# A change to a kernel

A Trainium2 kernel in raw Bass. Each change is traced through the code before it is run; then its result is given, and at the end why.

## The inputs

From the reference program:

~~~python
kernel_name = 'mk_perceiver_d2_seqx_r4_950e23'
~~~

The reference program's inputs, by name, type and shape:

~~~text
x: float32 [8, 64, 512]
ctx_512: float32 [8, 1601, 128]
L0_xattn_Wq: float32 [512, 512]
L0_xattn_Wkv_expand: float32 [1024, 128]
L0_xattn_Wout: float32 [512, 512]
L0_attn_w_qkv: float32 [512, 1536]
L0_attn_w_proj: float32 [512, 512]
L0_ffn_Wg: float32 [2, 512, 8]
L0_ffn_bg: float32 [2, 8]
L0_ffn_Wup: float32 [6, 512, 256]
L0_ffn_bup: float32 [6, 256]
L0_ffn_Wsw: float32 [6, 256, 256]
L0_ffn_bsw: float32 [6, 256]
L0_ffn_Wdn: float32 [6, 256, 512]
L0_ffn_bdn: float32 [6, 512]
L0_ffn_Wsu: float32 [512, 512]
L0_ffn_bsu: float32 [512]
L0_ffn_Wsa: float32 [256, 256]
L0_ffn_bsa: float32 [256]
L0_ffn_Wsd: float32 [512, 512]
L0_ffn_bsd: float32 [512]
L1_xattn_Wq: float32 [2048, 512]
L1_xattn_w_kc_q: float32 [16, 128, 384]
L1_xattn_w_kc_kv: float32 [16, 128, 128]
L1_xattn_W_qr: float32 [16, 384, 64]
L1_xattn_W_kr: float32 [16, 128, 64]
L1_xattn_Wo: float32 [512, 2048]
L1_attn_W_in: float32 [4384, 512]
L1_attn_conv_w: float32 [2304, 4]
L1_attn_conv_b: float32 [2304]
L1_attn_dt_bias: float32 [32]
L1_attn_A_log: float32 [32]
L1_attn_D_param: float32 [32]
L1_attn_norm_w: float32 [2048]
L1_attn_W_out: float32 [512, 2048]
L1_ffn_gate_w: float32 [512, 8]
L1_ffn_Wg: float32 [8, 512, 256]
L1_ffn_Wu: float32 [8, 512, 256]
L1_ffn_Wd: float32 [8, 256, 512]
L1_ffn_A: float32 [8, 512, 16]
L1_ffn_B: float32 [8, 16, 512]
~~~

## The kernel

This version passes the check below. Parts that the changes do not touch are left out, as marked.

~~~python
from contextlib import ExitStack
import numpy as np
import concourse.bass as bass
from concourse import mybir
F32 = mybir.dt.float32
F32R = mybir.dt.float32r
BF16 = mybir.dt.bfloat16
ALU = mybir.AluOpType
ACT = mybir.ActivationFunctionType
AX_X = mybir.AxisListType.X
P = 128
B, S, H = 8, 64, 512
T = B * S
FT = H // P
G = T // P
CTX, CD = 1601, 128
NH, HD = 16, 32
# ... lines 18 to 21 left out
XH, XQ, XR = 16, 384, 64
QT = XQ // P
KT = 13
LASTK = CTX - (KT - 1) * P
MH, MP, MN = 32, 64, 128
INNER = MH * MP
IT = INNER // P
CONV_K = 4
LORA = 16
MASKED = -1e30
CHUNK = 8 * P
def stream_plan():
    half = CHUNK // 2
# ... lines 35 to 43 left out
def plan_starts():
    starts, n = {}, 0
    for stage, widths, reps in stream_plan():
        starts.setdefault(stage, n)
        n += len(widths) * reps
    starts["end"] = n
    return starts
def offsets(fields):
    at, found = 0, {}
    for name, width in fields:
        found[name] = (at, width)
# ... lines 55 to 61 stand in the diff
    ("c_gate", 2 * FT * NE), ("c_gate_bias", 2 * NE), ("c_up_bias", NE * 2), ("c_sw_bias", NE * 2),
    ("c_down_bias", H), ("f_gate", FT * NE), ("dt_w", FT * MH), ("dt_bias", MH), ("a_log", MH),
    ("conv_w", (IT + 2) * CONV_K), ("conv_b", IT + 2), ("skip", IT), ("norm_w", IT)])
def shape_constants():
    c = np.zeros((P, CONSTANT_COLS), np.float32)
    def put(name, a):
        first, width = CONSTANTS[name]
        c[:a.shape[0], first:first + width] = a.reshape(a.shape[0], width)
    i = np.arange(P)
    same = i[:, None] // S == i[None, :] // S
    put("ident", np.eye(P, dtype=np.float32))
    put("mean", np.full((P, P), 1.0 / H, np.float32))
    rope = np.zeros((P, P), np.float32)
    rope[i[1::2], i[0::2]] = -1.0
# ... lines 76 to 82 stand in the diff
        inv = np.float32(1.0) / (10000.0 ** exponent).astype(np.float32)
        f = np.arange(n, dtype=np.float32)[:, None] * inv[None, :]
        return np.repeat(f, 2, axis=1)
    fb = np.tile(angles(S, HD).T, (HPT, 1))
    put("cos_b", np.cos(fb))
    put("sin_b", np.sin(fb))
    fq = angles(S, XQ).T
    sign_q = np.where(np.arange(XQ) < XQ // 2, -1.0, 1.0).astype(np.float32)[:, None]
    tiles = lambda a: a.reshape(QT, P, S).transpose(1, 0, 2)
# ... lines 92 to 101 left out
def lay_out(i):
    def tile(w, k, m):
        return w[k * P:(k + 1) * P, m * P:(m + 1) * P]
    def rows(a):
# ... lines 106 to 108 left out
        chunks.append(np.concatenate(tiles, axis=1))
# ... lines 110 to 180 left out
    widths = [w for _, body, reps in stream_plan() for _ in range(reps) for w in body]
# ... lines 182 to 184 left out
    def put(name, a):
        first, width = SMALLS[name]
        small[:a.shape[0], first:first + width] = a.reshape(a.shape[0], width)
# ... lines 188 to 212 left out
def perceiver_stack(nc, x_in, ctx_first, ctx_in, weights, small_in, constants_in, rope_k_in, x_out):
    starts = plan_starts()
    last_stage = LAST_STAGE
    with ExitStack() as held:
        def sb(name, shape, dt=F32, scope=None):
            return (scope or held).enter_context(nc.sbuf_tensor(name, shape, dt))
        def sem(name):
            return held.enter_context(nc.semaphore(name))
# ... lines 221 to 228 left out
        big = sb("big", [P, B * XH * S])
        psum = held.enter_context(nc.psum_tensor("psum", [P, 8, 512], F32))
        def bank(k):
            return psum[:, k, :]
        def by_batch(ap):
            return ap.rearrange("p (b s) -> p b s", s=S)
        def by_parity(ap, odd):
            return ap.rearrange("p (g e s) -> p g e s", e=2, s=S)[:, :, odd, :]
        def over_batches(ap):
            return ap.unsqueeze(1).broadcast_to([P, B, S])
        def constant(name, rows=P):
            first, width = CONSTANTS[name]
            return const[0:rows, first:first + width]
        def small_at(name, rows=P):
            first, width = SMALLS[name]
            return small[0:rows, first:first + width]
        ln_scope = ExitStack()
        xn = sb("xn", [P, 2, FT, T], F32R, ln_scope)
# ... lines 247 to 286 left out
        with ExitStack() as scope:
            conv_in = sb("conv_in", [P, 2, B, S + CONV_K - 1], F32, scope)
            conv_acc = sb("conv_acc", [P, 2, T], F32, scope)
# ... lines 290 to 310 stand in the diff
        ln_scope.close()
        with ExitStack() as scope:
            kv_t = sb("kv_t", [P, 2, 2, CTX + 1], F32R, scope)
# ... lines 314 to 321 left out
            sums = sb("sums", [P, 2, 2], F32, scope)
# ... lines 323 to 333 left out
        chunk_used = sem("chunk_used")
# ... lines 335 to 353 left out
        first, second = sem("first"), sem("second")
# ... lines 355 to 382 left out
        bc_done, conv_pad = sem("bc_done"), sem("conv_pad")
        conv_step, conv_silu = sem("conv_step"), sem("conv_silu")
        dt_done, dt_step, dt_exp, a_exp = sem("dt_done"), sem("dt_step"), sem("dt_exp"), sem("a_exp")
        g_done, g_masked = sem("g_done"), sem("g_masked")
# ... lines 387 to 394 stand in the diff
        block = held.enter_context(nc.Block())
        def chunk_regions():
            n = at = 0
            for stage, widths, reps in stream_plan():
                yield stage, n, at, widths, reps
                n += len(widths) * reps
                at += sum(widths) * P * reps
        def run_region(eng, region, step):
            _, n0, at0, widths, reps = region
# ... lines 404 to 408 left out
            first = 0
            if n0 == 0:
                for j, w in enumerate(widths):
                    step(j, 0, ats[j], j % 2, w)
                first = 1
# ... lines 414 to 427 left out
        def quarter_free(n):
            first = n - starts["C"]
# ... lines 430 to 433 left out
        def weight(slot, part, t, rows=P):
            return wpair[0:rows, slot, part, t * P:(t + 1) * P]
        @block.sync
        def _(sp):
# ... lines 438 to 447 left out
            for region in REGIONS:
# ... lines 449 to 452 left out
                if region[0] == "C":
                    for j in range(5 * NE):
                        n, at, half = region[1] + j, region[2] + P * (CHUNK // 2) * j, CHUNK // 2
# ... lines 456 to 471 left out
        def _(pool):
            def split(n, use, _, slot, width):
                pool.wait_ge(chunk_in[slot], 16 * (use - loads_before(region[1])) + 16)
                if not unslotted(n):
                    pool.wait_ge(chunk_used, n - 1)
                pool.sem_inc(pool_started, 1)
                pool.tensor_scalar(wpair[:, slot, 0, 0:width], landing[:, slot, 0:width], 1.0, 1.0,
                                   ALU.mult, ALU.mult).then_inc(chunk_high, 1)
                pool.wait_ge(chunk_high, n + 1)
                pool.tensor_tensor(wpair[:, slot, 1, 0:width], landing[:, slot, 0:width],
                                   wpair[:, slot, 0, 0:width].bitcast(F32), ALU.subtract
                                   ).then_inc(chunk_split, 1)
            def context_steps(b, buffer, reused):
                half = CD // 2
# ... lines 486 to 488 left out
                pool.tensor_tensor(kv_turn[:, :, half:CD], kv[:, :, 0:half], sin[:, :, half:CD],
                                   ALU.mult).then_inc(kv_step, 1)
                yield
                pool.wait_ge(kv_step, 3 * b + 1)
                pool.tensor_tensor(kv[:, :, :], kv[:, :, :], cos, ALU.mult).then_inc(kv_step, 1)
                yield
                pool.wait_ge(kv_step, 3 * b + 2)
                pool.tensor_tensor(kv[:, :, :], kv[:, :, :], kv_turn[:, :, :], ALU.add).then_inc(kv_step, 1)
# ... lines 497 to 501 left out
                pool.tensor_scalar(kv_pair[:, buffer, 0, :, :], kv[:, :, :], 1.0, 1.0, ALU.mult, ALU.mult
# ... lines 503 to 505 left out
                pool.tensor_tensor(kv_pair[:, buffer, 1, :, :], kv[:, :, :],
                                   kv_pair[:, buffer, 0, :, :].bitcast(F32), ALU.subtract
                                   ).then_inc(values_split, 1)
                yield
            def whole(steps):
# ... lines 511 to 522 stand in the diff
                pool.wait_ge(chunk_used, quarter_free(n))
                pool.sem_inc(pool_started, 1)
                pool.tensor_scalar(quarter_part(q, 0), quarter(landing, q), 1.0, 1.0, ALU.mult, ALU.mult
                                   ).then_inc(chunk_high, 1)
                pool.wait_ge(chunk_high, n + 1)
                pool.tensor_tensor(quarter_part(q, 1), quarter(landing, q), quarter_part(q, 0).bitcast(F32),
                                   ALU.subtract).then_inc(chunk_split, 1)
            for region in REGIONS:
                if region[0] == "C":
                    for j in range(5 * NE):
                        split_quarter(region[1] + j)
# ... lines 534 to 550 stand in the diff
                    continue
                _, n0, at0, widths, _ = region
                pool.wait_ge(tables_in, 16)
                steps = context_steps(0, 0, False)
                for part in range(5):
                    run_region(pool, ("D1", n0 + 6 * part, at0 + 3 * part * sum(widths) * P, widths, 3), split)
                    next(steps)
                run_region(pool, ("D1", n0 + 30, at0 + 15 * sum(widths) * P, widths, 1), split)
# ... lines 559 to 562 left out
        CB, DB, EB, FB = starts["C"], starts["D1"], starts["E"], starts["F"]
# ... lines 564 to 581 left out
        def context_groups(k, last):
# ... lines 583 to 585 left out
            before = [("exps", q) for q in range(3)] + order
# ... lines 587 to 592 left out
        def _(pe):
# ... lines 594 to 784 left out
            def two_tiles(n, slot, act, first_bank, signal, kts=FT, norm=None):
                chunk_ready(n)
                wide(slot, 0, act, bank(first_bank), kts, norm=norm).then_inc(signal, 1)
                wide(slot, kts, act, bank(first_bank + 1), kts).then_inc(chunk_used, 1)
# ... lines 789 to 1028 left out
            if runs("E"):
                layer_norm(4)
                chunk_ready(EB)
                wide(EB % 2, 0, xn, bank(0), norm=4).then_inc(bc_done, 1)
                wide(EB % 2, FT, xn, bank(1)).then_inc(chunk_used, 1)
                dt_w = small_at("dt_w").rearrange("p (k h) -> p k h", h=MH)
                for g in range(G):
                    for k in range(FT):
# ... lines 1037 to 1094 stand in the diff
                    n = E_OUT + c
                    chunk_ready(n)
                    pe.wait_ge(gh_low, 2 * c + 2)
                    for kk in range(2):
                        for m in range(FT):
                            mm = product(bank(4 + m), tile_of((E_OUT + j) % 2, FT * kk + m),
                                         lambda part, kk=kk: gated_pair[:, 2 * (j % 2) + kk, part, :],
                                         stop=last and kk == 1)
# ... lines 1103 to 1110 left out
            if runs("F"):
                layer_norm(5)
                chunk_ready(FB)
                wide(FB % 2, 0, xn, bank(7), norm=5).then_inc(chunk_used, 1)
# ... lines 1115 to 1140 left out
        def _(act):
# ... lines 1142 to 1163 left out
            def attention_exps(u):
                for pair in range(2):
                    heads = prob[:, u % 2, 2 * pair:2 * pair + 2, :, :].rearrange("p h c k -> p (h c k)")
# ... lines 1167 to 1254 left out
            if runs("D"):
# ... lines 1256 to 1287 left out
                def exps(i, k, r):
# ... lines 1289 to 1293 left out
                    for c in (2, 3):
                        at, width = ROW_CHUNKS[c]
                        act.activation(expo[:, buffer, r, at:at + width], bank(c)[:, 0:width], ACT.Exp,
                                       bias=neg_m[:, r:r + 1], accum_out=part_sum[:, buffer, r, c - 1:c]
                                       ).then_inc(exp_done, 1)
                def exp_t_in(i, k, q, k_bank):
                    act.wait_ge(exp_t, 7 * (8 * i + k) + q + 1)
                    rows, width = (P, 512) if q < 6 else (LASTK, 256)
                    act.copy(expo_t[0:rows, q % 4, 0, 0:width], bank(k_bank)[0:rows, 0:width]
                             ).then_inc(exp_t_high, 1)
                def units(i, last):
                    for k in range(8):
# ... lines 1306 to 1324 left out
                        after = (i, k + 1) if k < 7 else None if last else (i + 1, 0)
# ... lines 1326 to 1353 left out
                def latents_in(h, buffer):
# ... lines 1355 to 1358 left out
                    act.copy(lat_pair[:, buffer, 0, :], bank(buffer)).then_inc(lat_high, 1)
# ... lines 1360 to 1366 left out
                with act.Fori(1, XH // 2 - 1) as i:
# ... lines 1368 to 1370 left out
                for j in range(2):
                    latents_in(XH - 2 + j, j)
            if runs("E"):
# ... lines 1374 to 1430 stand in the diff
                act.activation(rstd[:, :], bank(3), ACT.Ln, bias=eps[:, 0:1], scale=H / INNER).then_inc(norm_log, 1)
                act.wait_ge(norm_log, 1)
                act.activation(rstd[:, :], rstd[:, :], ACT.Exp, scale=-0.5).then_inc(norm_inv, 1)
                with act.Fori(1, 4) as i:
# ... lines 1435 to 1437 left out
            if runs("F"):
                layer_norm(5)
                act.wait_ge(chunk_used, FB + 1)
                act.copy(lora_h[:, :], bank(7)).then_inc(lora_in, 1)
                gate_exps(2, 3)
                def expert_f(e):
                    expert = 2 * NE + e
                    act.wait_ge(mid_step, 4 * expert)
                    for m in range(2):
                        act.wait_ge(first, e + 1) if m == 0 else act.wait_ge(chunk_used, f_chunks(e)[0] + 1)
                        act.activation(act_o[:, m, :], bank(m), ACT.Silu).then_inc(silu_done, 1)
# ... lines 1449 to 1453 left out
        def _(dve):
            def low(out, value, high):
                return dve.tensor_tensor(out, value, high.bitcast(F32), ALU.subtract)
            def layer_norm(k):
                dve.wait_ge(ln_mean, k + 1)
                for f in range(FT):
                    dve.tensor_tensor(xc[:, f, :], x[:, f, :], bank(LN_BANKS[k][0]), ALU.subtract).then_inc(ln_centred, 1)
                dve.wait_ge(ln_rstd, k + 1)
                for f in range(FT + 1):
                    if f < FT:
                        dve.tensor_tensor(xc[:, f, :], xc[:, f, :], rstd[:, :], ALU.mult).then_inc(ln_normal, 1)
                    if f:
                        dve.wait_ge(ln_high, 4 * k + f)
                        low(xn[:, 1, f - 1, :], xc[:, f - 1, :], xn[:, 0, f - 1, :]).then_inc(ln_low, 1)
# ... lines 1468 to 1478 left out
            dve.tensor_copy(ident_b[:, :], constant("ident")).then_inc(setup, 1)
            dve.tensor_copy(mask_b[:, :, :], constant("causal").unsqueeze(1).broadcast_to([P, 4, S])).then_inc(setup, 1)
# ... lines 1481 to 1490 left out
            def rope(u):
# ... lines 1492 to 1697 left out
            if runs("D"):
# ... lines 1699 to 1757 left out
                        dve.tensor_scalar(diag[:, k % 2, r, :], constant("ident"), sums[:, 1, r:r + 1], float(H),
                                          ALU.mult, ALU.mult).then_inc(diagonal, 1)
                def exp_t_in(i, k, q, k_bank):
                    dve.wait_ge(exp_t_high, 7 * (8 * i + k) + q + 1)
                    rows, width = (P, 512) if q < 6 else (LASTK, 256)
                    low(expo_t[0:rows, q % 4, 1, 0:width], bank(k_bank)[0:rows, 0:width],
                        expo_t[0:rows, q % 4, 0, 0:width]).then_inc(exp_t_low, 1)
                def units(i, last):
                    for k in range(8):
# ... lines 1767 to 1792 left out
                        dve.tensor_tensor(big[:, bass.ds(256 * unit, 256)], out_c[:, :], bank(6)[:, 256:512],
                                          ALU.mult).then_inc(context_done, 1)
# ... lines 1795 to 1817 left out
                def latents_in(h, buffer):
                    dve.wait_ge(lat_high, h + 1)
                    low(lat_pair[:, buffer, 1, :], bank(buffer), lat_pair[:, buffer, 0, :]).then_inc(lat_low, 1)
                head_context(0, 0)
                head_context(1, 1)
                with dve.Fori(0, XH // 2 - 1) as i:
# ... lines 1824 to 1827 left out
                    latents_in(XH - 2 + j, j)
                for m in range(FT):
                    dve.wait_ge(d_out, m + 1) if m < FT - 1 else dve.wait_ge(chunk_used, D3B + XH + 1)
# ... lines 1831 to 1853 stand in the diff
                dt, a = heads(dt_s[:, 0, :]), heads(dt_s[:, 1, :])
                dve.wait_ge(dt_done, 1)
                dve.tensor_tensor(dt, heads(bank(2)[:, 0:G * MH]), small_at("dt_bias").unsqueeze(1).broadcast_to([P, G, MH]),
                                  ALU.add).then_inc(dt_step, 1)
                dve.wait_ge(dt_step, 1)
# ... lines 1859 to 1864 stand in the diff
                dve.tensor_tensor(dt_s[:, 0, :], dt_s[:, 1, :], dt_s[:, 4, :], ALU.add).then_inc(dt_step, 1)
                dve.wait_ge(dt_step, 4)
                dve.wait_ge(a_exp, 1)
                dve.scalar_tensor_tensor(out=a, in0=dt, scalar=-1.0, in1=exp_a[:, :].unsqueeze(1).broadcast_to([P, G, MH]),
# ... lines 1869 to 1936 stand in the diff
                dve.wait_ge(norm_inv, 1)
                for m in range(FT):
# ... lines 1939 to 1941 left out
                    dve.tensor_tensor(y_sum[:, m % 2, :], bank(4 + m), rstd[:, :], ALU.mult).then_inc(e_scaled, 1)
                    dve.wait_ge(e_scaled, m + 1)
                    dve.tensor_tensor(x[:, m, :], x[:, m, :], y_sum[:, m % 2, :], ALU.add).then_inc(x_ready, 1)
            if runs("F"):
# ... lines 1946 to 1950 left out
                dve.tensor_tensor(lora_w[:, :], lora_h[:, :], bank(4), ALU.mult).then_inc(lora_in, 1)
# ... lines 1952 to 1954 left out
                low(lora_pair[:, 1, :], lora_w[:, :], lora_pair[:, 0, :]).then_inc(lora_in, 1)
                def expert_f(e):
                    if not isinstance(e, int):
                        dve.wait_ge(second, 2 * NE + e + 1)
# ... lines 1959 to 1981 left out
~~~

## The check

Each version is built for the chip and then run in the instruction-level simulator with its race detector on. The run must end, and the outputs must be finite and agree with the reference within bounds. A version can fail by a data race, a semaphore race, a deadlock, NaN or inf, wrong values, a read of memory that it has not written, or a refusal by the build. The simulator fills memory that was never written with NaN and refuses most reads of bytes that still belong to an earlier tile.

## Change 1, to the kernel above

~~~diff
--- before.py
+++ after.py
@@ -55,7 +55,7 @@
         at += width
     return found, at
 CONSTANTS, CONSTANT_COLS = offsets([
-    ("ident", P), ("mean", P), ("rope", P), ("causal", S), ("upto", P), ("after", P),
+    ("ident", P), ("mean", P), ("rope", P), ("causal", S), ("upto", S), ("after", P),
     ("cos_b", S), ("sin_b", S), ("cos_q", QT * S), ("sin_q", QT * S),
     ("lower", NE * NE), ("select", NE * P), ("select_lora", P)])
 SMALLS, SMALL_COLS = offsets([
@@ -76,7 +76,7 @@
     rope[i[0::2], i[1::2]] = 1.0
     put("rope", rope)
     put("causal", np.where(np.arange(S)[None, :] <= i[:, None] % S, 0.0, MASKED).astype(np.float32))
-    put("upto", (same & (i[:, None] <= i[None, :])).astype(np.float32))
+    put("upto", (i[:, None] % S <= np.arange(S)[None, :]).astype(np.float32))
     put("after", (same & (i[:, None] > i[None, :])).astype(np.float32))
     def angles(n, dim):
         exponent = (np.arange(0, dim, 2, dtype=np.float32) / np.float32(dim)).astype(np.float64)
@@ -290,21 +290,19 @@
             bc_t = sb("bc_t", [P, 2, T], F32, scope)
             dt_s = sb("dt_s", [P, 5, G * MH], F32, scope)
             exp_a = sb("exp_a", [P, MH], F32, scope)
-            g_mask = sb("g_mask", [P, G, P], F32, scope)
+            g_mask = sb("g_mask", [P, G, S], F32, scope)
             xs_t = sb("xs_t", [P, 2, 2, T], F32, scope)
             silu_g = sb("silu_g", [P, 2, 2, T], F32, scope)
-            decay_in = sb("decay_in", [P, 2, G, 4, P], F32R, scope)
+            decay_in = sb("decay_in", [P, 2, 2, G, 4, S], F32R, scope)
             a_pair = sb("a_pair", [P, 2, G * MH], F32R, scope)
             after_r = sb("after_r", [P, P], F32R, scope)
-            decay = sb("decay", [P, G, 4, P], F32, scope)
-            mix = sb("mix", [P, G, 4, P], F32, scope)
+            mix = sb("mix", [P, G, 4, S], F32, scope)
             xdt = sb("xdt", [P, G, 4, MP], F32, scope)
             y_sum = sb("y_sum", [P, 2, T], F32, scope)
-            y_gated = sb("y_gated", [P, 2, T], F32, scope)
             y_sq = sb("y_sq", [P, 2, T], F32, scope)
             sq_sum = sb("sq_sum", [P, T], F32, scope)
-            gated_pair = decay_in[:, :, :, :, :].rearrange("p a g h t -> p (a g) (h t)").rearrange(
-                "p (k a) t -> p k a t", a=2)
+            gated_pair = decay_in[:, :, :, :, :, :].rearrange("p b a g h t -> p (b a g h t)").rearrange(
+                "p (k a t) -> p k a t", k=4, a=2)
         with ExitStack() as scope:
             ctx_pair = sb("ctx_pair", [P, 2, 2, T], F32R, scope)
             lat_pair = sb("lat_pair", [P, 2, 2, T], F32R, scope)
@@ -387,8 +385,9 @@
         xs_done, gate_done, xs_copied, gate_silu = sem("xs_done"), sem("gate_done"), sem("xs_copied"), sem("gate_silu")
         decay_low = sem("decay_low")
         decay_ready, decay_sum, decay_exp, mixed = sem("decay_ready"), sem("decay_sum"), sem("decay_exp"), sem("mixed")
-        xs_turned, xdt_ready = sem("xs_turned"), sem("xdt_ready")
-        y_done, y_step, y_squared = sem("y_done"), sem("y_step"), sem("y_squared")
+        xs_turned, xdt_ready, conv_last = sem("xs_turned"), sem("xdt_ready"), sem("conv_last")
+        y_done, y_added, y_gated = sem("y_done"), sem("y_added"), sem("y_gated")
+        y_squared, sq_added = sem("y_squared"), sem("sq_added")
         norm_sum, norm_log, norm_inv = sem("norm_sum"), sem("norm_log"), sem("norm_inv")
         gh_high, gh_low = sem("gh_high"), sem("gh_low")
         e_out, e_scaled = sem("e_out"), sem("e_scaled")
@@ -511,12 +510,23 @@
                 for _ in steps:
                     pass
             def decays_low(i):
-                upto = constant("upto").unsqueeze(1).broadcast_to([P, 4, P])
+                upto = constant("upto").unsqueeze(1).unsqueeze(1).broadcast_to([P, 2, 4, S])
                 a_low = a_pair[:, 1, :].bitcast(F32).rearrange("p (g h) -> p g h", h=MH)
-                for g in range(G):
-                    pool.tensor_tensor(decay_in[:, 1, g, :, :], upto,
-                                       a_low[:, g, bass.ds(4 * i, 4)].unsqueeze(2).broadcast_to([P, 4, P]), ALU.mult
-                                       ).then_inc(decay_low, 1)
+                if i >= 2:
+                    pool.wait_ge(decay_sum, 2 * i - 2)
+                for half in range(2):
+                    pool.tensor_tensor(decay_in[:, i % 2, 1, 2 * half:2 * half + 2, :, :], upto,
+                                       a_low[:, 2 * half:2 * half + 2, 4 * i:4 * i + 4].unsqueeze(3)
+                                       .broadcast_to([P, 2, 4, S]), ALU.mult).then_inc(decay_low, 1)
+            def squares_added(i):
+                for m in range(2):
+                    pool.wait_ge(y_squared, 2 * i + m + 1)
+                    if i or m:
+                        pool.wait_ge(sq_added, 2 * i + m)
+                        pool.tensor_tensor(sq_sum[:, :], sq_sum[:, :], y_sq[:, m, :], ALU.add).then_inc(sq_added, 1)
+                    else:
+                        pool.tensor_scalar(sq_sum[:, :], y_sq[:, m, :], 1.0, 1.0, ALU.mult, ALU.mult
+                                           ).then_inc(sq_added, 1)
             def split_quarter(n):
                 q = quarter_of(n)
                 pool.wait_ge(quarter_in[q], 16 * ((n - starts["C"]) // 4) + 16)
@@ -534,17 +544,21 @@
                     continue
                 if region[0] == "E" and region[1] == starts["E"] + 1:
                     _, n0, at0, widths, reps = region
-                    def split_chunk(i, j):
-                        split(n0 + 2 * i + j, (n0 + j) // 2 + i, at0, (n0 + j) % 2, widths[j])
-                    split_chunk(0, 0)
+                    def split_chunk(j):
+                        n = n0 + j
+                        split(n, n // 2, at0, n % 2, widths[j % 2])
+                    split_chunk(0)
+                    split_chunk(1)
                     pool.wait_ge(dt_step, 7)
                     decays_low(0)
-                    with pool.Fori(0, reps - 1) as i:
-                        split_chunk(i, 1)
-                        split(n0 + 2 + 2 * i, n0 // 2 + 1 + i, at0, n0 % 2, widths[0])
-                        pool.wait_ge(decay_sum, 4 * i + 4)
-                        decays_low(i + 1)
-                    split_chunk(reps - 1, 1)
+                    for i in range(1, reps):
+                        split_chunk(2 * i)
+                        decays_low(i)
+                        if i >= 2:
+                            squares_added(i - 2)
+                        split_chunk(2 * i + 1)
+                    squares_added(reps - 2)
+                    squares_added(reps - 1)
                     continue
                 if region[0] != "D1":
                     run_region(pool, region, split)
@@ -1037,58 +1051,72 @@
                         mm = pe.matmul(bank(2)[:, g * MH:(g + 1) * MH], xc[:, k, g * P:(g + 1) * P], dt_w[:, k, :],
                                        start=k == 0, stop=k == FT - 1)
                 mm.then_inc(dt_done, 1)
-                pe.wait_ge(conv_silu, 2)
-                for g in range(G):
-                    cols = slice(g * P, (g + 1) * P)
-                    mm = pe.matmul(bank(3)[:, cols], bc_t[:, 0, cols], bc_t[:, 1, cols], start=True, stop=True)
-                mm.then_inc(g_done, 1)
-                pe.wait_ge(dt_step, 1)
-                pe.wait_ge(g_masked, 1)
-                def mamba_outputs(i):
-                    pe.wait_ge(mixed, 4 * i + 4)
-                    for m in range(2):
-                        pe.wait_ge(xdt_ready, 2 * i + 2)
-                        for hh in range(2):
-                            for g in range(G):
-                                mm = pe.matmul(bank(4 + m)[hh * MP:(hh + 1) * MP, g * P:(g + 1) * P],
-                                               xdt[:, g, 2 * m + hh, :], mix[:, g, 2 * m + hh, :],
-                                               start=True, stop=True)
-                        mm.then_inc(y_done, 1)
-                def mamba_tiles(i, buffer, before):
-                    n = EB + 1 + 2 * i
-                    slot = (EB + 1) % 2
+                def state_scores():
+                    pe.wait_ge(conv_silu, 2)
+                    for g in range(G):
+                        for half in range(2):
+                            cols = slice((2 * g + half) * S, (2 * g + half + 1) * S)
+                            mm = pe.matmul(bank(3)[half * S:(half + 1) * S, g * S:(g + 1) * S], bc_t[:, 0, cols],
+                                           bc_t[:, 1, cols], start=True, stop=True)
+                    mm.then_inc(g_done, 1)
+                def inner_tiles(i):
                     pe.wait_ge(xs_copied, 2 * i + 2)
-                    two_tiles(n, slot, xn, 0, xs_done)
-                    for g in range(G):
-                        if g == 2 and before:
-                            mamba_outputs(i - 1)
-                        pe.wait_ge(decay_ready, 4 * i + g + 1)
-                        if g >= 2:
-                            pe.wait_ge(decay_exp, 4 * i + g - 1)
-                        pe.wait_ge(decay_low, 4 * i + g + 1)
+                    pe.wait_ge(conv_last, 2 * i + 2)
+                    two_tiles(EB + 1 + 2 * i, (EB + 1) % 2, xn, 0, xs_done)
+                def gate_tiles(i):
+                    if i:
+                        pe.wait_ge(gate_silu, 2 * i)
+                    else:
+                        pe.wait_ge(dt_step, 1)
+                    two_tiles(EB + 2 + 2 * i, EB % 2, xn, 2, gate_done)
+                def decay_sums(i):
+                    if i:
+                        pe.wait_ge(mixed, 2 * i)
+                    for half in range(2):
+                        pe.wait_ge(decay_ready, 2 * i + half + 1)
+                        pe.wait_ge(decay_low, 2 * i + half + 1)
                         for part in range(2):
-                            mm = pe.matmul(bank(6 + g % 2), after_r[:, :],
-                                           decay_in[:, part, g, :, :].rearrange("p h t -> p (h t)"),
-                                           start=part == 0, stop=part == 1)
+                            mm = pe.matmul(bank(6 + half), after_r[:, :],
+                                           decay_in[:, i % 2, part, 2 * half:2 * half + 2, :, :]
+                                           .rearrange("p g h t -> p (g h t)"), start=part == 0, stop=part == 1)
                         mm.then_inc(decay_sum, 1)
-                    if before:
-                        pe.wait_ge(gate_silu, 2 * i)
-                    two_tiles(n + 1, 1 - slot, xn, 2, gate_done)
+                def turn_inner(i):
                     pe.wait_ge(conv_silu, 2 * i + 4)
-                    if before:
-                        pe.wait_ge(y_step, 8 * i - 6)
+                    if i:
+                        pe.wait_ge(y_gated, 2 * i)
                     for m in range(2):
                         for g in range(G):
                             cols = slice(g * P, (g + 1) * P)
-                            mm = pe.transpose(bank(4 + m)[:, cols], xs_t[:, buffer, m, cols], constant("ident"))
+                            mm = pe.transpose(bank(4 + m)[:, cols], xs_t[:, i % 2, m, cols], constant("ident"))
                     mm.then_inc(xs_turned, 1)
-                for i in range(2):
-                    mamba_tiles(i, i, i > 0)
-                with pe.Fori(1, IT // 4) as i:
-                    for j in range(2):
-                        mamba_tiles(2 * i + j, j, True)
+                def mamba_outputs(i):
+                    pe.wait_ge(mixed, 2 * i + 2)
+                    pe.wait_ge(xdt_ready, 2 * i + 2)
+                    for m in range(2):
+                        for g in range(G):
+                            for hh in range(2):
+                                for half in range(2):
+                                    rows = slice(half * S, (half + 1) * S)
+                                    at = (G * m + g) * S
+                                    mm = pe.matmul(bank(4 + half)[hh * MP:(hh + 1) * MP, at:at + S],
+                                                   xdt[rows, g, 2 * m + hh, :], mix[rows, g, 2 * m + hh, :],
+                                                   start=True, stop=True)
+                    mm.then_inc(y_done, 1)
+                inner_tiles(0)
+                state_scores()
+                pe.wait_ge(g_masked, 1)
+                gate_tiles(0)
+                decay_sums(0)
+                turn_inner(0)
+                for i in range(1, IT // 2):
+                    inner_tiles(i)
+                    decay_sums(i)
+                    mamba_outputs(i - 1)
+                    gate_tiles(i)
+                    turn_inner(i)
                 mamba_outputs(IT // 2 - 1)
-                pe.wait_ge(y_step, 4 * IT)
+                pe.wait_ge(y_gated, IT)
+                pe.wait_ge(sq_added, IT)
                 pe.matmul(bank(3), constant("mean"), sq_sum[:, :], start=True, stop=True).then_inc(norm_sum, 1)
                 open_sums()
                 def output_chunk(c, j, last=False):
@@ -1374,57 +1402,69 @@
                 layer_norm(4)
                 act.activation(exp_a[:, :], small_at("a_log"), ACT.Exp).then_inc(a_exp, 1)
                 act.wait_ge(conv_pad, 1)
-                def conv_input(m, earlier):
-                    if earlier is not None:
-                        act.wait_ge(conv_step, earlier)
-                    act.copy(conv_in[:, m, :, CONV_K - 1:], by_batch(bank(m))).then_inc(xs_copied, 1)
-                act.wait_ge(bc_done, 1)
-                conv_input(0, None)
-                act.wait_ge(chunk_used, EB + 1)
-                conv_input(1, None)
+                conv_w, conv_b = small_at("conv_w"), small_at("conv_b")
+                def conv_inputs(v, first, second, tile):
+                    for m in range(2):
+                        act.wait_ge(*(first, second)[m])
+                        if v:
+                            act.wait_ge(conv_step, 6 * v + m - 1)
+                        act.copy(conv_in[:, m, :, CONV_K - 1:], by_batch(bank(m))).then_inc(xs_copied, 1)
+                        if v:
+                            act.wait_ge(conv_silu, 2 * v + m - 1)
+                        w = CONV_K * (tile + m) + CONV_K - 1
+                        act.activation(conv_acc[:, m, :], bank(m), ACT.Identity, bias=conv_b[:, tile + m:tile + m + 1],
+                                       scale=conv_w[:, w:w + 1]).then_inc(conv_last, 1)
+                conv_inputs(0, (bc_done, 1), (chunk_used, EB + 1), IT)
                 act.wait_ge(dt_step, 3)
                 act.activation(dt_s[:, 3, :], dt_s[:, 2, :], ACT.Exp).then_inc(dt_exp, 1)
                 act.wait_ge(dt_exp, 1)
                 act.activation(dt_s[:, 4, :], dt_s[:, 3, :], ACT.Ln, bias=1.0).then_inc(dt_exp, 1)
-                for m in range(2):
-                    act.wait_ge(conv_step, m + 7)
-                    act.activation(bc_t[:, m, :], conv_acc[:, m, :], ACT.Silu).then_inc(conv_silu, 1)
+                def conv_silus(v, out):
+                    for m in range(2):
+                        act.wait_ge(conv_step, 6 * v + m + 5)
+                        act.activation(out(m), conv_acc[:, m, :], ACT.Silu).then_inc(conv_silu, 1)
+                conv_silus(0, lambda m: bc_t[:, m, :])
+                def inner_in(i):
+                    conv_inputs(i + 1, (xs_done, i + 1), (chunk_used, EB + 2 + 2 * i), 2 * i)
+                def decay_exps(i):
+                    for half in range(2):
+                        act.wait_ge(decay_sum, 2 * i + half + 1)
+                        act.activation(bank(6 + half), bank(6 + half), ACT.Exp).then_inc(decay_exp, 1)
+                def inner_silus(i):
+                    if i >= 2:
+                        act.wait_ge(y_added, 4 * i - 4)
+                    conv_silus(i + 1, lambda m: xs_t[:, i % 2, m, :])
+                def gate_silus(i, m):
+                    if i >= 2:
+                        act.wait_ge(y_gated, 2 * i - 2)
+                    act.wait_ge(gate_done, i + 1) if m == 0 else act.wait_ge(chunk_used, EB + 3 + 2 * i)
+                    act.activation(silu_g[:, i % 2, m, :], bank(2 + m), ACT.Silu).then_inc(gate_silu, 1)
                 def squares(i):
                     for m in range(2):
-                        act.wait_ge(y_step, 8 * i + 3 + m)
-                        act.activation(y_sq[:, m, :], y_gated[:, m, :], ACT.Square).then_inc(y_squared, 1)
-                def mamba_tiles(i, buffer):
-                    n = EB + 1 + 2 * i
-                    for m in range(2):
-                        act.wait_ge(xs_done, i + 1) if m == 0 else act.wait_ge(chunk_used, n + 1)
-                        conv_input(m, 8 * i + m + 7)
-                    for g in range(G):
-                        act.wait_ge(decay_sum, 4 * i + g + 1)
-                        if not (isinstance(i, int) and i == 0):
-                            act.wait_ge(mixed, 4 * i + g - 3)
-                        act.activation(decay[:, g, :, :].rearrange("p h t -> p (h t)"), bank(6 + g % 2),
-                                       ACT.Exp).then_inc(decay_exp, 1)
-                    if not (isinstance(i, int) and i < 2):
-                        act.wait_ge(y_step, 8 * i - 12)
-                    for m in range(2):
-                        act.wait_ge(conv_step, 8 * i + m + 15)
-                        act.activation(xs_t[:, buffer, m, :], conv_acc[:, m, :], ACT.Silu).then_inc(conv_silu, 1)
-                    for m in range(2):
-                        act.wait_ge(gate_done, i + 1) if m == 0 else act.wait_ge(chunk_used, n + 2)
-                        act.activation(silu_g[:, buffer, m, :], bank(2 + m), ACT.Silu).then_inc(gate_silu, 1)
-                    if not (isinstance(i, int) and i == 0):
+                        act.wait_ge(y_gated, 2 * i + m + 1)
+                        if i:
+                            act.wait_ge(sq_added, 2 * i + m - 1)
+                        act.activation(y_sq[:, m, :], big[:, T * (2 * i + m):T * (2 * i + m + 1)], ACT.Square
+                                       ).then_inc(y_squared, 1)
+                for i in range(IT // 2):
+                    inner_in(i)
+                    if i:
+                        decay_exps(i)
+                    inner_silus(i)
+                    gate_silus(i, 0)
+                    if i:
                         squares(i - 1)
-                for i in range(2):
-                    mamba_tiles(i, i)
-                with act.Fori(1, IT // 4) as i:
-                    for j in range(2):
-                        mamba_tiles(2 * i + j, j)
+                    gate_silus(i, 1)
+                    if i == 0:
+                        decay_exps(0)
                 squares(IT // 2 - 1)
                 def gated_high(c, j):
                     for kk in range(2):
-                        act.copy(gated_pair[:, 2 * (j % 2) + kk, 0, :], big[:, bass.ds(T * (2 * c + kk), T)]
-                                 ).then_inc(gh_high, 1)
-                act.wait_ge(y_step, 4 * IT)
+                        act.activation(gated_pair[:, 2 * (j % 2) + kk, 0, :], big[:, bass.ds(T * (2 * c + kk), T)],
+                                       ACT.Copy, scale=small_at("norm_w")[:, bass.ds(2 * c + kk, 1)]
+                                       ).then_inc(gh_high, 1)
+                act.wait_ge(y_gated, IT)
+                act.wait_ge(decay_sum, IT)
                 gated_high(0, 0)
                 gated_high(1, 1)
                 act.wait_ge(norm_sum, 1)
@@ -1831,23 +1871,18 @@
                     add_tile(m, 4 + m)
             if runs("E"):
                 layer_norm(4)
-                upto = constant("upto")
-                conv_w, conv_b = small_at("conv_w"), small_at("conv_b")
-                dve.memset(sq_sum[:, :], 0.0)
+                conv_w = small_at("conv_w")
                 dve.memset(conv_in[:, :, :, 0:CONV_K - 1], 0.0).then_inc(conv_pad, 1)
                 def convolve(v, tile):
                     accs = [by_batch(conv_acc[:, m, :]) for m in range(2)]
-                    for m in range(2):
-                        dve.wait_ge(xs_copied, 2 * v + m + 1)
-                        if not (isinstance(v, int) and v == 0):
-                            dve.wait_ge(conv_silu, 2 * v + m - 1)
-                        dve.tensor_scalar(accs[m], conv_in[:, m, :, 0:S], conv_w[:, bass.ds(CONV_K * (tile + m), 1)],
-                                          conv_b[:, bass.ds(tile + m, 1)], ALU.mult, ALU.add).then_inc(conv_step, 1)
-                    for t in range(1, CONV_K):
+                    for t in range(CONV_K - 1):
                         for m in range(2):
-                            dve.wait_ge(conv_step, 8 * v + 2 * t + m - 1)
-                            dve.scalar_tensor_tensor(out=accs[m], in0=conv_in[:, m, :, t:t + S],
-                                                     scalar=conv_w[:, bass.ds(CONV_K * (tile + m) + t, 1)],
+                            if t == 0:
+                                dve.wait_ge(conv_last, 2 * v + m + 1)
+                            else:
+                                dve.wait_ge(conv_step, 6 * v + 2 * t + m - 1)
+                            w = CONV_K * (tile + m) + t
+                            dve.scalar_tensor_tensor(out=accs[m], in0=conv_in[:, m, :, t:t + S], scalar=conv_w[:, w:w + 1],
                                                      in1=accs[m], op0=ALU.mult, op1=ALU.add).then_inc(conv_step, 1)
                 def heads(ap):
                     return ap.rearrange("p (g h) -> p g h", h=MH)
@@ -1859,6 +1894,7 @@
                 dve.tensor_scalar(dt_s[:, 1, :], dt_s[:, 0, :], 0.0, None, ALU.max).then_inc(dt_step, 1)
                 dve.scalar_tensor_tensor(out=dt_s[:, 2, :], in0=dt_s[:, 0, :], scalar=-1.0, in1=dt_s[:, 0, :],
                                          op0=ALU.mult, op1=ALU.min).then_inc(dt_step, 1)
+                dve.tensor_copy(after_r[:, :], constant("after"))
                 convolve(0, IT)
                 dve.wait_ge(dt_exp, 2)
                 dve.wait_ge(dt_step, 3)
@@ -1869,68 +1905,73 @@
                                          op0=ALU.mult, op1=ALU.mult).then_inc(dt_step, 1)
                 dve.wait_ge(dt_step, 5)
                 dve.tensor_copy(a_pair[:, 0, :], dt_s[:, 1, :]).then_inc(dt_step, 1)
-                dve.tensor_copy(after_r[:, :], constant("after"))
                 dve.wait_ge(dt_step, 6)
                 low(a_pair[:, 1, :], dt_s[:, 1, :], a_pair[:, 0, :]).then_inc(dt_step, 1)
-                dve.wait_ge(g_done, 1)
-                dve.tensor_tensor(g_mask[:, :, :], bank(3).rearrange("p (g t) -> p g t", g=G),
-                                  upto.unsqueeze(1).broadcast_to([P, G, P]), ALU.mult).then_inc(g_masked, 1)
-                def outputs_a(i, buffer):
-                    for m in range(2):
-                        dve.wait_ge(y_done, 2 * i + m + 1)
-                        dve.scalar_tensor_tensor(out=y_sum[:, m, :], in0=xs_t[:, buffer, m, :],
-                                                 scalar=small_at("skip")[:, bass.ds(2 * i + m, 1)], in1=bank(4 + m),
-                                                 op0=ALU.mult, op1=ALU.add).then_inc(y_step, 1)
-                    for m in range(2):
-                        dve.wait_ge(y_step, 8 * i + m + 1)
-                        dve.wait_ge(gate_silu, 2 * i + m + 1)
-                        dve.tensor_tensor(y_gated[:, m, :], y_sum[:, m, :], silu_g[:, buffer, m, :], ALU.mult
-                                          ).then_inc(y_step, 1)
-                def outputs_b(i):
-                    for m in range(2):
-                        dve.wait_ge(y_step, 8 * i + m + 3)
-                        dve.tensor_scalar(big[:, bass.ds(T * (2 * i + m), T)], y_gated[:, m, :],
-                                          small_at("norm_w")[:, bass.ds(2 * i + m, 1)], None, ALU.mult
-                                          ).then_inc(y_step, 1)
-                    for m in range(2):
-                        dve.wait_ge(y_squared, 2 * i + m + 1)
-                        dve.wait_ge(y_step, 8 * i + m + 6)
-                        dve.tensor_tensor(sq_sum[:, :], sq_sum[:, :], y_sq[:, m, :], ALU.add).then_inc(y_step, 1)
-                def mamba_tiles(i, buffer):
-                    for g in range(G):
-                        dve.tensor_tensor(decay_in[:, 0, g, :, :], upto.unsqueeze(1).broadcast_to([P, 4, P]),
-                                          heads(a_pair[:, 0, :].bitcast(F32))[:, g, bass.ds(4 * i, 4)].unsqueeze(2)
-                                          .broadcast_to([P, 4, P]), ALU.mult
-                                          ).then_inc(decay_ready, 1)
-                    convolve(i + 1, 2 * i)
-                    if not (isinstance(i, int) and i == 0):
-                        outputs_a(i - 1, 1 - buffer)
-                    for g in range(G):
-                        dve.wait_ge(decay_exp, 4 * i + g + 1)
-                        dve.tensor_tensor(mix[:, g, :, :], decay[:, g, :, :],
-                                          g_mask[:, g, :].unsqueeze(1).broadcast_to([P, 4, P]), ALU.mult
-                                          ).then_inc(mixed, 1)
+                def decays(i):
+                    upto = constant("upto").unsqueeze(1).unsqueeze(1).broadcast_to([P, 2, 4, S])
+                    a_high = heads(a_pair[:, 0, :].bitcast(F32))
+                    if i >= 2:
+                        dve.wait_ge(decay_sum, 2 * i - 2)
+                    for half in range(2):
+                        dve.tensor_tensor(decay_in[:, i % 2, 0, 2 * half:2 * half + 2, :, :], upto,
+                                          a_high[:, 2 * half:2 * half + 2, 4 * i:4 * i + 4].unsqueeze(3)
+                                          .broadcast_to([P, 2, 4, S]), ALU.mult).then_inc(decay_ready, 1)
+                def mixes(i):
+                    if i:
+                        dve.wait_ge(y_done, i)
+                    for half in range(2):
+                        dve.wait_ge(decay_exp, 2 * i + half + 1)
+                        dve.tensor_tensor(mix[:, 2 * half:2 * half + 2, :, :],
+                                          bank(6 + half).rearrange("p (g h t) -> p g h t", g=2, h=4),
+                                          g_mask[:, 2 * half:2 * half + 2, :].unsqueeze(2).broadcast_to([P, 2, 4, S]),
+                                          ALU.mult).then_inc(mixed, 1)
+                def inner_by_dt(i):
                     dve.wait_ge(xs_turned, i + 1)
                     for m in range(2):
                         dve.tensor_tensor(xdt[:, :, 2 * m:2 * m + 2, :],
                                           bank(4 + m).rearrange("p (g h d) -> p g h d", g=G, h=2),
-                                          dt[:, :, bass.ds(4 * i + 2 * m, 2)].unsqueeze(3).broadcast_to([P, G, 2, MP]),
-                                          ALU.mult).then_inc(xdt_ready, 1)
-                    if not (isinstance(i, int) and i == 0):
-                        outputs_b(i - 1)
-                for i in range(2):
-                    mamba_tiles(i, i)
-                with dve.Fori(1, IT // 4) as i:
-                    for j in range(2):
-                        mamba_tiles(2 * i + j, j)
-                outputs_a(IT // 2 - 1, 1)
-                outputs_b(IT // 2 - 1)
+                                          dt[:, :, 4 * i + 2 * m:4 * i + 2 * m + 2].unsqueeze(3)
+                                          .broadcast_to([P, G, 2, MP]), ALU.mult).then_inc(xdt_ready, 1)
+                def halves(ap):
+                    return ap.rearrange("p (g e t) -> p e g t", e=2, t=S)
+                def outputs(i):
+                    y = [psum[:, 4:6, G * S * m:G * S * (m + 1)].rearrange("p e (g t) -> p e g t", t=S) for m in range(2)]
+                    dve.wait_ge(y_done, i + 1)
+                    for m in range(2):
+                        for half in range(2):
+                            sums = bank(4 + half)[:, G * S * m:G * S * (m + 1)].rearrange("p (g t) -> p g t", t=S)
+                            dve.scalar_tensor_tensor(out=sums, in0=by_parity(xs_t[:, i % 2, m, :], half),
+                                                     scalar=small_at("skip")[:, 2 * i + m:2 * i + m + 1], in1=sums,
+                                                     op0=ALU.mult, op1=ALU.add).then_inc(y_added, 1)
+                    for m in range(2):
+                        dve.wait_ge(y_added, 4 * i + 2 * m + 2)
+                        dve.wait_ge(gate_silu, 2 * i + m + 1)
+                        dve.tensor_tensor(halves(big[:, T * (2 * i + m):T * (2 * i + m + 1)]), y[m],
+                                          halves(silu_g[:, i % 2, m, :]), ALU.mult).then_inc(y_gated, 1)
+                decays(0)
+                dve.wait_ge(g_done, 1)
+                dve.tensor_tensor(g_mask[:, :, :], bank(3)[:, 0:G * S].rearrange("p (g t) -> p g t", g=G),
+                                  constant("upto").unsqueeze(1).broadcast_to([P, G, S]), ALU.mult).then_inc(g_masked, 1)
+                convolve(1, 0)
+                decays(1)
+                for i in range(1, IT // 2):
+                    mixes(i - 1)
+                    inner_by_dt(i - 1)
+                    convolve(i + 1, 2 * i)
+                    outputs(i - 1)
+                    if i + 1 < IT // 2:
+                        decays(i + 1)
+                mixes(IT // 2 - 1)
+                inner_by_dt(IT // 2 - 1)
+                outputs(IT // 2 - 1)
                 def gated_low(c, j):
                     for kk in range(2):
                         dve.wait_ge(gh_high, 2 * c + kk + 1)
                         buffer = 2 * (j % 2) + kk
-                        low(gated_pair[:, buffer, 1, :], big[:, bass.ds(T * (2 * c + kk), T)],
-                            gated_pair[:, buffer, 0, :]).then_inc(gh_low, 1)
+                        dve.scalar_tensor_tensor(out=gated_pair[:, buffer, 1, :], in0=big[:, bass.ds(T * (2 * c + kk), T)],
+                                                 scalar=small_at("norm_w")[:, bass.ds(2 * c + kk, 1)],
+                                                 in1=gated_pair[:, buffer, 0, :].bitcast(F32),
+                                                 op0=ALU.mult, op1=ALU.subtract).then_inc(gh_low, 1)
                 with dve.Fori(0, 4) as i:
                     for j in range(2):
                         gated_low(2 * i + j, j)
~~~

### Trace

1. The diff, hunk by hunk.
 - Constants: `upto` shrinks from P to S columns and becomes `i % S <= t`.
 - Buffers: `g_mask` and `mix` are halved; `decay` and `y_gated` go; `decay_in` becomes [P, 2, 2, G, 4, S] with a flat `gated_pair` view.
 - Semaphores: `y_step` goes; `conv_last`, `y_added`, `y_gated` and `sq_added` arrive.
 - Pool: unrolled loop, double-buffered `decays_low`, new `squares_added`.
 - PE: per-batch scores in bank 3, sums in banks 6 and 7, outputs in banks 4 and 5 by half.
 - ACT: last convolution tap, in-place exp, squares from `big`, scaled `gated_high`.
 - DVE: three-tap `convolve`, `decays`, `mixes`, `inner_by_dt`, `outputs`, scaled `gated_low`.

2. Shapes. IT = 2048/128 = 16, so there are 8 trips. Old `decay_in` had 2·4·4·128 = 4096 elements; the new one has 2·2·4·4·64 = 4096. `gated_pair` is k=4, a=2, t=512, again 4096. Everything else shrinks, so space is no concern.

3. Arithmetic of the masks. `after` still sums only rows of the same 64-row batch. For output row j and column t, the sum covers j < i <= t inside the row's own batch, because `upto` applies `% S` to the row. `g_mask` zeroes t < j. Scores sit at partitions `half*S` and columns `g*S`, matching batch 2g+half. The values agree with the old block-diagonal form.

4. Convolution. Is the last tap applied once? `conv_in[:, m, :, 3:]` is the current input, and ACT's `Identity` from the same bank with scale index `CONV_K*(tile+m)+3` plus bias seeds `conv_acc`. DVE then runs taps 0..2, six increments per v. For v=0, tap 1 m=0 waits 1 (tap 0 m=0 done), and silu waits 5 and 6. For v=1, ACT's copy waits `conv_step` 5 and 6, and its seed waits `conv_silu` 1 and 2. At v=8, silu waits 53 and 54, the total being 54. DVE waits only `conv_last`, not `xs_copied`, yet reads `conv_in`; the copy precedes the seed on ACT, which the Trainium skill calls strict FIFO, so the later increment covers it.

5. Banks 0 and 1. `inner_tiles(i)` waits for `xs_copied` and `conv_last` 2i+2, both readers of the banks. `chunk_used` after chunk EB+1+2i is EB+2+2i, what `inner_in` waits for; after the gate chunk it is EB+3+2i, matching `gate_silus`. Closed.

6. Banks 2 and 3. `gate_tiles(0)` follows `dt_step` 1 (bank 2 read) and `g_masked` 1 (bank 3 read). Later trips wait `gate_silu` 2i. DVE reads `g_mask` in `mixes(0)` with no wait of its own on `g_masked`; its `decay_exp` wait follows PE's sums, which follow PE's `g_masked` wait. That chain orders it.

7. Banks 6 and 7. `decay_sums(i)` waits `mixed` 2i. ACT exponentiates bank 6+half in place after `decay_sum` 2i+half+1, and DVE waits `decay_exp` 2i+half+1. While DVE reads bank 6, ACT can work only on bank 7. No same-bank meeting remains.

8. `decay_in` reuse. At i=2 Pool and DVE wait `decay_sum` 2, meaning trip 0's sums are finished, and trip 0 used the same buffer. At i=7 the wait is 12, trip 5 done. ACT waits `decay_sum` 16 before `gated_high` overwrites the alias.

9. Banks 4 and 5. `turn_inner(i)` waits `y_gated` 2i, so `outputs(i-1)` has read both. `mamba_outputs` waits `xdt_ready` 2i+2, so the transposes have been read. Do two row tiles write one bank? Row half 0 always writes bank 4 and half 1 always bank 5; `hh` selects column tiles. The skill's PSUM page warns against different row tiles in one bank, and this layout keeps them apart. No output accumulates across matmuls, so clearing written-bits is harmless.

10. `outputs`. The in-place addition uses bank(4+half) as its only PSUM input, and the gate multiplication has one PSUM input over two banks with p, e, g, t dims. Columns (4m+g)·64 match the write. `y_added` rises by 4 per trip; the waits 4i+2 and 4i+4 cover each m. `xs_t` reuse waits `y_added` 4i-4 and `silu_g` reuse waits `y_gated` 2i-2, both the end of trip i-2. `mix` reuse waits `y_done` i, and `xdt` is rewritten only after that wait.

11. Squares. Pool's first trip writes `sq_sum` by copy, replacing the removed memset. ACT rewrites `y_sq[m]` after `sq_added` 2i+m-1; for i=1 that is 1 and 2. The final PE read waits `sq_added` 16, and 8·2 increments are issued.

12. Cycles? Trip 0: ACT `inner_in(0)` gives `conv_last` 4, DVE passes `g_done` and `convolve(1, 0)`, ACT then supplies silu, gate and exp; PE turns; DVE mixes. Trip 1: PE needs `mixed` 2, `decay_ready` 4 and `decay_low` 4; DVE issued `decays(1)` earlier and Pool's `decays_low(1)` follows `split_chunk(2)`, whose slot is freed by chunk EB+1. `squares(0)` needs `outputs(0)`, which needs `y_done` 1, issued by PE before `gate_tiles(1)`. Trip i on Pool: `squares_added(i-2)` precedes `split_chunk(2i+1)`, and needs only ACT trip i-1, which needs chunks up to 2i-1, already split. At the end `squares(7)` wants `sq_added` 14, supplied by `squares_added(6)`. No cycle.

13. Pool chunk indices. n = n0+j gives use n//2 and slot n % 2; the old (n0+j)//2 + i is the same for each chunk. Sixteen splits are issued, as before.

14. Norm weight. `big` now holds unscaled values, so squares stay unscaled, while `gated_high` uses `ACT.Copy` with a per-partition scale and `gated_low` subtracts that rounded value from big·norm_w. High plus low equals the old product. Does Copy accept a pointer scale? The skill's ScalarE page says an ACTIVATE takes pointer scale and mentions special operand handling for Copy without detail; the builder's rule for it is not printed. This stays the one residual doubt.

15. Weighing. No count, bank or order fails. The riskiest new access is PE's half-row outputs against DVE's in-place use of banks 4 and 5, closed by `pe.wait_ge(y_gated, 2 * i)` and the `xdt_ready` wait. The forecast is a pass, with a small chance of a build refusal on the scaled Copy.

Verdict before the run: it passes the check (chance of passing: 82 in 100).

### Result

The version passed the check. It also gave the right result on a Trainium2 chip.

## Why change 1 passed

A near version was refused by the build:

~~~text
AssertionError: scalar_tensor_tensor: in0 lowers to [[2048, 128], [64, 2], [128, 4], [1, 64]], which has 3 free dimensions of more than one element; the compiler back end takes at most two besides the partition dimension (contiguous dimensions merge: slice or rearrange the operand so that they do, or issue one scalar_tensor_tensor per outer index) (the compiler back end: "ScalarTensorTensor instruction requires 2D or 3D inputs")
  line 2018, in kernel: perceiver_stack(nc, *args, out)
  line 1493, in perceiver_stack: @block.vector
  line 1959, in _: outputs(i - 1)
  line 1941, in outputs: dve.scalar_tensor_tensor(out=y[m], in0=halves(xs_t[:, i % 2, m, :]),
~~~

From that version to this one:

~~~diff
--- before.py
+++ after.py
@@ -1433,5 +1433,5 @@
                 def inner_silus(i):
                     if i >= 2:
-                        act.wait_ge(y_added, 2 * i - 2)
+                        act.wait_ge(y_added, 4 * i - 4)
                     conv_silus(i + 1, lambda m: xs_t[:, i % 2, m, :])
                 def gate_silus(i, m):
@@ -1939,9 +1939,11 @@
                     dve.wait_ge(y_done, i + 1)
                     for m in range(2):
-                        dve.scalar_tensor_tensor(out=y[m], in0=halves(xs_t[:, i % 2, m, :]),
-                                                 scalar=small_at("skip")[:, 2 * i + m:2 * i + m + 1], in1=y[m],
-                                                 op0=ALU.mult, op1=ALU.add).then_inc(y_added, 1)
+                        for half in range(2):
+                            sums = bank(4 + half)[:, G * S * m:G * S * (m + 1)].rearrange("p (g t) -> p g t", t=S)
+                            dve.scalar_tensor_tensor(out=sums, in0=by_parity(xs_t[:, i % 2, m, :], half),
+                                                     scalar=small_at("skip")[:, 2 * i + m:2 * i + m + 1], in1=sums,
+                                                     op0=ALU.mult, op1=ALU.add).then_inc(y_added, 1)
                     for m in range(2):
-                        dve.wait_ge(y_added, 2 * i + m + 1)
+                        dve.wait_ge(y_added, 4 * i + 2 * m + 2)
                         dve.wait_ge(gate_silu, 2 * i + m + 1)
                         dve.tensor_tensor(halves(big[:, T * (2 * i + m):T * (2 * i + m + 1)]), y[m],
~~~

The easiest place to break was the skip addition in `outputs`, where the result is split by batch parity across banks 4 and 5. The near version took all of it in one `scalar_tensor_tensor` with `in0=halves(xs_t[:, i % 2, m, :])`. The message lists that operand as partition 128, then 2 at step 64, 4 at step 128 and 64 at step 1: three free dimensions that cannot merge.

The rule comes from the message: `scalar_tensor_tensor` takes at most two besides the partition dimension.

This version loops `for half in range(2)` and uses `by_parity(xs_t[:, i % 2, m, :], half)`. That leaves 4 at step 128 and 64 at step 1. `sums` is 256 contiguous columns of one bank. The following multiplication keeps the parity dimension in its operands, but it is a `tensor_tensor`, and this build accepted it.

Splitting doubles the count to four `y_added` per trip. The waits follow: `4 * i + 2 * m + 2` covers both halves of tile m before gating, and `4 * i - 4` holds ACT's rewrite of `xs_t` until trip i-2 has been read. The old waits with the new count were not run.

PE's next transposes into banks 4 and 5 wait for `y_gated` 2i, after both reads of those banks.

The trace in hindsight. The forecast was right. Steps 9 and 10 decided it: they followed banks 4 and 5 and counted four `y_added` per trip with waits 4i+2 and 4i+4. Step 10 checked the PSUM inputs of the addition but never counted its free dimensions, the point on which the near version was refused; it therefore reached the right place without the deciding rule. Step 14 left open whether `ACT.Copy` takes a pointer scale; the accepted build and the correct results in the simulator and on the chip settle that for this use.

To carry over. When a `scalar_tensor_tensor` is re-laid over batches and banks, count each operand's free dimensions after contiguous ones merge; if it is split per outer index, recount every wait on its semaphore.
